# A change to a kernel

A Trainium2 kernel in Tile for eight cores. Each change is traced through the code before it is run; then its result is given, and at the end why.

## The inputs

From the reference program:

~~~python
kernel_name = 'mk_sandwich_d1_jaxref_r4_15874d'
~~~

The reference program's inputs, by name, type and shape, before any split over the cores:

~~~text
L0_attn_x: bfloat16 [4, 512, 1024]
L0_attn_w_qkv: bfloat16 [1536, 1024]
L0_attn_b_qkv: bfloat16 [1536]
L0_attn_w_o: bfloat16 [1024, 1024]
L0_attn_b_o: bfloat16 [1024]
L0_ffn_gate_w: bfloat16 [8, 1024]
L0_ffn_base_w: bfloat16 [1024, 1024]
L0_ffn_base_b: bfloat16 [1024]
L0_ffn_lora_A: bfloat16 [8, 16, 1024]
L0_ffn_lora_B: bfloat16 [8, 1024, 16]
~~~

## The kernel

This version passes the check below.

~~~python
import math
from contextlib import ExitStack
import ml_dtypes
import numpy as np
import concourse.bass as bass
import concourse.tile as tile
from concourse import mybir
from concourse.kernels.custom_comms.operand import DstId, remote_transfer
from concourse.libnrt import (
    PhysicalAddress,
    get_dma_mask_from_physical,
    logical_to_physical_core_id,
)
BF = mybir.dt.bfloat16
F32 = mybir.dt.float32
ACT = mybir.ActivationFunctionType
ALU = mybir.AluOpType
AX = mybir.AxisListType
GROUPS = [list(range(8))]
EPS = 1e-5
def input_shard_spec():
    return {
        "L0_attn_x": (("core_a", "core_b"), None, None),
        "L0_attn_w_o": (("core_a", "core_b", "hbm"), None),
        "L0_ffn_base_w": (("core_a", "core_b", "hbm"), None),
        "L0_ffn_lora_A": (("core_a", "core_b", "hbm"), None, None),
        "L0_ffn_lora_B": (None, ("core_a", "core_b", "hbm"), None),
    }
def _consts():
    p = np.arange(128)
    t = np.arange(512)
    inv = 1.0 / 10000.0 ** (np.arange(0, 32, 2, dtype=np.float32) / 32)
    ang = t[None, :].astype(np.float32) * inv[(p % 32) // 2][:, None]
    cos = np.cos(ang)
    sin = np.sin(ang) * np.where(p % 2 == 0, -1.0, 1.0)[:, None]
    perm = np.zeros((128, 128), np.float32)
    perm[p ^ 1, p] = 1.0
    ident = np.eye(128, dtype=np.float32)
    u = np.arange(896)[None, :] - 384
    above = np.where(u > p[:, None], -1e30, 0.0)
    below = np.where(u < p[:, None], -1e30, 0.0)
    sel = np.zeros((128, 128), np.float32)
    sel[0, :] = -1.0
    blk = (p[:, None] // 32 == np.arange(4)[None, :]).astype(np.float32)
    ones = np.ones((128, 128), np.float32)
    parts = [ident, perm, ones, cos, sin, blk, above, below, sel]
    return np.concatenate(parts, 1).astype(ml_dtypes.bfloat16)
C_ID, C_PERM, C_ONE, C_COS, C_SIN, C_BLK, C_END = np.cumsum(
    [0, 128, 128, 128, 512, 512, 4]
).tolist()
SAFE = 63.0
def kernel(tc, ins, outs):
    nc = tc.nc
    out = outs[0]
    x = ins["L0_attn_x"]
    w_qkv, b_qkv = ins["L0_attn_w_qkv"], ins["L0_attn_b_qkv"]
    w_o, b_o = ins["L0_attn_w_o"], ins["L0_attn_b_o"]
    gate_w = ins["L0_ffn_gate_w"]
    base_w, base_b = ins["L0_ffn_base_w"], ins["L0_ffn_base_b"]
    lora_A, lora_B = ins["L0_ffn_lora_A"], ins["L0_ffn_lora_B"]
    scale = 1.0 / math.sqrt(32.0)
    of = out.rearrange("b s d -> (b s) d")
    ctab = nc.inline_tensor(_consts(), name="ctab")
    hs_sp = nc.sync.partition_id() % 2
    hs_pl = nc.gpsimd.partition_id() % 2
    with (
        tc.sbuf_pool(name="sb", bufs=1) as sb,
        tc.psum_pool(name="ps", bufs=2) as ps,
        nc.allow_low_precision("bf16 intermediates"),
        nc.allow_non_contiguous_dma("small weights"),
        ExitStack() as es,
        ExitStack() as early,
    ):
        ea = early.enter_context(tc.sbuf_pool(name="ea", bufs=1))
        wk = early.enter_context(tc.sbuf_pool(name="wk", bufs=2))
        nc.scalar.preload_act_table_set("natural_log_exp_and_others")
        xs = ea.tile([128, 4, 1024], BF, name="xs")
        ct = sb.tile([128, C_END], BF, name="ct")
        wq = ea.tile([128, 6, 1024], BF, name="wq")
        wor = ea.tile([128, 1024], BF, name="wor")
        wbs = ea.tile([128, 1024], BF, name="wbs")
        las = ea.tile([16, 1024], BF, name="las")
        lbs = ea.tile([128, 8, 16], BF, name="lbs")
        gws = ea.tile([8, 1024], BF, name="gws")
        brq = ea.tile([1, 768], BF, name="brq")
        brow = ea.tile([1, 512], BF, name="brow")
        brows = sb.tile([128, 2, 1024], BF, name="brows")
        xo = sb.tile([128, 2, 1024], BF, name="xo")
        def load_x(t, eng):
            eng.dma_start(out=xs[:, t, :], in_=x[0, t * 128 : (t + 1) * 128, :])
        def load_q(g):
            rows = w_qkv[bass.ds(hs_sp * 512, 512), :]
            nc.sync.dma_start(
                out=wq[:, g, :],
                in_=rows.rearrange("(j g d) i -> g j d i", j=4, g=4)[g],
            )
        epst = sb.tile([128, 1], F32, name="epst")
        warm = ea.tile([128, 512], BF, name="warm")
        nc.gpsimd.memset(warm[:], 1.0)
        nc.gpsimd.memset(epst[:], EPS)
        minus = sb.tile([128, 128], F32, name="minus")
        csum = sb.tile([128, 9, 16], F32, name="csum")
        nc.gpsimd.memset(minus[:], -1.0)
        load_x(0, nc.sync)
        load_x(1, nc.scalar)
        nc.scalar.dma_start(out=ct[:, 0:C_COS], in_=ctab[:, 0:C_COS])
        load_x(2, nc.sync)
        load_x(3, nc.scalar)
        for i in range(2):
            nc.sync.dma_start(
                out=wq[:, 4 + i, :],
                in_=w_qkv[bass.ds(hs_sp * 128 + 1024 + 256 * i, 128), :],
            )
        load_q(0)
        nc.sync.dma_start(out=ct[:, C_COS:], in_=ctab[:, C_COS:C_END])
        for g in range(1, 4):
            load_q(g)
        nc.sync.dma_start(out=wor[:], in_=w_o[:, :])
        nc.sync.dma_start(out=wbs[:], in_=base_w[:, :])
        nc.sync.dma_start(
            out=xo[:],
            in_=x[0, bass.ds(hs_sp * 256, 256), :].rearrange("(t p) d -> p t d", t=2),
        )
        nc.gpsimd.dma_start(
            out=brq[:, 0:512], in_=b_qkv[bass.ds(hs_pl * 512, 512)].unsqueeze(0)
        )
        for i in range(2):
            nc.gpsimd.dma_start(
                out=brq[:, 512 + 128 * i : 640 + 128 * i],
                in_=b_qkv[bass.ds(hs_pl * 128 + 1024 + 256 * i, 128)].unsqueeze(0),
            )
        nc.gpsimd.dma_start(out=las[:], in_=lora_A[0, :, :])
        nc.gpsimd.dma_start(out=gws[:], in_=gate_w[:, :])
        nc.gpsimd.dma_start(out=lbs[:], in_=lora_B[:, :, :].rearrange("e o r -> o e r"))
        for i, b in enumerate((b_o, base_b)):
            nc.gpsimd.dma_start(
                out=brows[:, i, :], in_=b[:].unsqueeze(0).to_broadcast([128, 1024])
            )
        ident = ct[:, C_ID : C_ID + 128]
        pack_o = ea.tile([128, 1024], BF, name="pack_o")
        pack_f = ea.tile([128, 1280], BF, name="pack_f")
        ag_o = sb.tile([128, 8, 1024], BF, name="ag_o")
        ag_f9 = sb.tile([128, 9, 1280], BF, name="ag_f")
        ag_f = ag_f9[:, 0:8, :]
        low = ag_f9[:, :, 1024:1152].rearrange("p e (k r) -> p e k r", k=8)
        nc.gpsimd.memset(ag_f9[:, 8, 1024:1152], 0.0)
        xa = sb.tile([128, 4, 256], BF, name="xa")
        both = (0, 1)
        later = (
            ((4,), both), ((5,), both), ((6, 7), (0,)), ((3,), both), ((6, 7), (1,)),
        )
        pieces = (
            (((1, 2), (1,)), ((1, 2), (0,))) + later,
            (((1,), (1,)), ((1,), (0,)), ((2,), both)) + later,
        )
        gath = {
            (t, rs, ns): sb.tile(
                [128, len(rs), 512 * len(ns)], BF, name=f"gath{t}_{rs[0]}_{ns[0]}"
            )
            for t in range(2)
            for rs, ns in pieces[t]
        }
        cc = es.enter_context(
            tc.collective(
                replica_groups=GROUPS,
                shared_outs=[ag_o[:], ag_f]
                + [xa[:]]
                + [a[:] for a in gath.values()],
                sems=3 + len(gath),
            )
        )
        s_ago, s_agf = cc.sems[0:2]
        s_xa, s_out = cc.sems[2], dict(zip(gath, cc.sems[3:]))
        def mm(o, l, r, start=True, stop=True):
            nc.tensor.matmul(o, l, r, start=start, stop=stop, skip_group_check=True)
        def rsqrt(var, scl, name):
            rs = wk.tile([128, 2], F32, name="rs_" + name)
            nc.scalar.activation(
                out=rs[:, 0:1], in_=var, func=ACT.Ln, bias=epst[:], scale=scl
            )
            nc.scalar.activation(
                out=rs[:, 1:2], in_=rs[:, 0:1], func=ACT.Exp, scale=-0.5
            )
            return rs[:, 1:2]
        def ln_stats(halves, name):
            st = wk.tile([128, 2, 6], F32, name="st_" + name)
            for i, h in enumerate(halves):
                nc.vector.bn_stats(out=st[:, i, :], in_=h)
            mv = wk.tile([128, 2], F32, name="mv_" + name)
            nc.vector.bn_aggr(out=mv[:], in_=st[:].rearrange("p a b -> p (a b)"))
            return mv[:, 0:1], rsqrt(mv[:, 1:2], 1.0, name)
        kz = [ea.tile([128, 512], BF, name=f"kz{j}") for j in range(4)]
        wos = ea.tile([128, 2, 4, 128], BF, name="wos")
        iota = sb.tile([128, 8], F32, name="iota")
        xT = ea.tile([128, 8, 512], BF, name="xT")
        wqT = [ea.tile([128, 8, 128], BF, name=f"wqT{i}") for i in range(6)]
        vs = ea.tile([128, 4, 4, 33], BF, name="vs")
        bcol = sb.tile([128, 6], F32, name="bcol")
        qk = [ea.tile([128, 512], BF, name=f"qk{g}") for g in range(4)]
        sq = [ea.tile([128, 512], BF, name=f"sq{g}") for g in range(5)]
        cosT, sinT = ct[:, C_COS : C_COS + 512], ct[:, C_SIN : C_SIN + 512]
        late_evac = []
        def evac(eng, dst, src):
            if eng == "late":
                late_evac.append((dst, src))
                return
            if eng == "act":
                nc.scalar.copy(out=dst, in_=src)
            else:
                nc.vector.tensor_copy(out=dst, in_=src)
        def turn(src, dst, eng, tag="t"):
            pt = ps.tile(
                [128, 8, 128], BF, name="pt", tag=tag,
                bufs={"t": 2, "big": 3}.get(tag, 1),
            )
            for kt in range(8):
                nc.tensor.transpose(pt[:, kt, :], src(kt), ident)
            evac(eng, dst, pt[:])
        def turn_q(i, eng, tag="t"):
            turn(lambda kt: wq[:, i, kt * 128 : (kt + 1) * 128], wqT[i][:], eng, tag)
        xl, mr = {}, {}
        def stats1(t):
            mr[t] = ln_stats([xs[:, t, 0:512], xs[:, t, 512:1024]], "ln1")
        def half_stats1(t, h):
            if h == 0:
                mr[t] = wk.tile([128, 2, 6], F32, name="st_ln1")
            nc.vector.bn_stats(
                out=mr[t][:, h, :], in_=xs[:, t, h * 512 : (h + 1) * 512]
            )
            if h == 1:
                mv = wk.tile([128, 2], F32, name="mv_ln1")
                nc.vector.bn_aggr(out=mv[:], in_=mr[t][:].rearrange("p a b -> p (a b)"))
                mr[t] = mv[:, 0:1], rsqrt(mv[:, 1:2], 1.0, "ln1")
        def stats1_act(t):
            junk = wk.tile([128, 1024], BF, name="junk", bufs=1)
            acc = wk.tile([128, 3], F32, name="acc")
            nc.scalar.activation(
                out=junk[:], in_=xs[:, t, :], func=ACT.Identity, accum_out=acc[:, 0:1]
            )
            nc.scalar.mul(out=acc[:, 1:2], in_=acc[:, 0:1], mul=-1.0 / 1024)
            yield
            nc.scalar.activation(
                out=junk[:], in_=xs[:, t, :], func=ACT.Square, bias=acc[:, 1:2],
                accum_out=acc[:, 2:3],
            )
            mr[t] = acc[:, 1:2], rsqrt(acc[:, 2:3], 1.0 / 1024, "ln1")
        def norm1(t, negated=False):
            xl[t] = wk.tile([128, 1024], BF, name="xl", bufs=4)
            nc.vector.tensor_scalar(
                out=xl[t][:], in0=xs[:, t, :], scalar1=mr[t][0], scalar2=mr[t][1],
                op0=ALU.add if negated else ALU.subtract, op1=ALU.mult,
            )
        def turn_x(t, eng, tag="t"):
            turn(
                lambda kt: xl[t][:, kt * 128 : (kt + 1) * 128],
                xT[:, :, t * 128 : (t + 1) * 128], eng, tag,
            )
        def proj_mm(pq, g, h, first):
            hs = slice(h * 256, (h + 1) * 256)
            for kt in range(8):
                mm(pq[:, hs], wqT[g][:, kt, :], xT[:, kt, hs], first and kt == 0, kt == 7)
        def rope_in(pq, g, eng):
            qb = wk.tile([128, 512], BF, name="qb", bufs=3)
            if eng == "act":
                nc.scalar.activation(
                    out=qb[:], in_=pq, func=ACT.Identity, bias=bcol[:, g : g + 1]
                )
            else:
                nc.vector.tensor_scalar(
                    out=qb[:], in0=pq, scalar1=bcol[:, g : g + 1], scalar2=None,
                    op0=ALU.add,
                )
            return qb
        def rope_turn(qb):
            pr = ps.tile([128, 512], F32, name="pr", tag="t")
            mm(pr[:], ct[:, C_PERM : C_PERM + 128], qb[:])
            return pr
        def rope_cos(qb, eng):
            t1 = wk.tile([128, 512], BF, name="t1", bufs=3)
            eng.tensor_mul(out=t1[:], in0=qb[:], in1=cosT)
            return t1
        def rope_sin(pr):
            t2 = wk.tile([128, 512], BF, name="t2", bufs=3)
            nc.vector.tensor_mul(out=t2[:], in0=pr[:], in1=sinT)
            return t2
        def rope_sum(g, t1, t2, js=None):
            if g < 4:
                nc.vector.tensor_add(out=qk[g][:], in0=t1[:], in1=t2[:])
                return
            for j in js:
                r = slice(32 * j, 32 * j + 32)
                nc.vector.tensor_add(out=kz[j][r, :], in0=t1[r, :], in1=t2[r, :])
        def square(g, qb, eng=nc.gpsimd):
            eng.tensor_mul(out=sq[g][:], in0=qb[:], in1=qb[:])
        wbc = ea.tile([128, 1024], BF, name="wbc")
        def centre():
            st = wk.tile([128, 2, 6], F32, name="st_b")
            for i in range(2):
                nc.vector.bn_stats(out=st[:, i, :], in_=wbs[:, i * 512 : (i + 1) * 512])
            mv = wk.tile([128, 2], F32, name="mv_b")
            nc.vector.bn_aggr(out=mv[:], in_=st[:].rearrange("p a b -> p (a b)"))
            nc.vector.tensor_scalar(
                out=wbc[:], in0=wbs[:], scalar1=mv[:, 0:1], scalar2=None,
                op0=ALU.subtract,
            )
        def big():
            return ps.tile([128, 512], F32, name="pqb", tag="big", bufs=3)[:]
        with tc.manual_schedule(
            engines={
                mybir.EngineType.PE, mybir.EngineType.Activation,
                mybir.EngineType.DVE, mybir.EngineType.Pool,
            }
        ):
            wz = ps.tile([128, 512], F32, name="wz", tag="t")
            for i in range(12):
                mm(wz[:], warm[:, 0:128], warm[:])
            nc.gpsimd.tensor_copy(
                out=brow[:].rearrange("p (g j d) -> p g j d", j=4, g=4),
                in_=brq[:, 0:512].rearrange("p (j g d) -> p g j d", j=4, g=4),
            )
            for j in range(4):
                nc.gpsimd.memset(kz[j][:], 0.0)
            nc.gpsimd.memset(vs[:, :, :, 32], 1.0)
            nc.gpsimd.iota(
                iota[:], pattern=[[1, 8]], base=0, channel_multiplier=0,
                allow_small_or_imprecise_dtypes=True,
            )
            def idle(n):
                wz = ps.tile([128, 512], F32, name="wz", tag="t")
                for i in range(n):
                    mm(wz[:], warm[:, 0:128], warm[:])
            one = stats1_act(1)
            next(one)
            stats1(0)
            next(one, None)
            half_stats1(2, 0)
            half_stats1(2, 1)
            norm1(0)
            half_stats1(3, 0)
            turn_x(0, "act")
            half_stats1(3, 1)
            norm1(1, True)
            norm1(2)
            norm1(3)
            turn_q(4, "dve", "o0")
            turn_q(5, "late", "big")
            turn_q(0, "late", "o1")
            late_evac.reverse()
            turn_x(1, "act")
            turn_x(2, "act", "big")
            turn_x(3, "dve", "u")
            for w in late_evac:
                evac("act", *w)
            pb = ps.tile([128, 6], F32, name="pb", tag="t")
            one1 = ct[0:1, C_ONE : C_ONE + 1]
            pqk, pq0 = big(), [big(), big()]
            proj_mm(pqk, 4, 0, True)
            for g in range(4):
                mm(pb[:, g : g + 1], brow[:, g * 128 : (g + 1) * 128], one1)
            for i in range(2):
                mm(pb[:, 4 + i : 5 + i], brq[:, 512 + 128 * i : 640 + 128 * i], one1)
            nc.vector.tensor_copy(out=bcol[:], in_=pb[:])
            proj_mm(pqk, 4, 1, False)
            qbk = rope_in(pqk, 4, "act")
            t1k = rope_cos(qbk, nc.gpsimd)
            half = [slice(h * 256, (h + 1) * 256) for h in range(2)]
            qb0, t1q, t2q = (
                wk.tile([128, 512], BF, name=n, bufs=3) for n in ("qb", "t1", "t2")
            )
            def rope_half(h):
                nc.scalar.activation(
                    out=qb0[:, half[h]], in_=pq0[h][:, half[h]], func=ACT.Identity,
                    bias=bcol[:, 0:1],
                )
                yield
                nc.vector.tensor_mul(
                    out=t1q[:, half[h]], in0=qb0[:, half[h]], in1=cosT[:, half[h]]
                )
                if h == 0:
                    rope_sum(4, t1k, t2k, (0,))
                pr = ps.tile([128, 512], F32, name="pr", tag="t")
                mm(pr[:, 0:256], ct[:, C_PERM : C_PERM + 128], qb0[:, half[h]])
                nc.vector.tensor_mul(
                    out=t2q[:, half[h]], in0=pr[:, 0:256], in1=sinT[:, half[h]]
                )
                nc.vector.tensor_add(
                    out=qk[0][:, half[h]], in0=t1q[:, half[h]], in1=t2q[:, half[h]]
                )
            proj_mm(pq0[0], 0, 0, True)
            prk = rope_turn(qbk)
            proj_mm(pq0[1], 0, 1, True)
            t2k = rope_sin(prk)
            ropes = [rope_half(h) for h in range(2)]
            for r in (0, 0, 1):
                next(ropes[r], None)
            pv = ps.tile([128, 4, 128], F32, name="pv", tag="o0", bufs=1)
            def value(t):
                for kt in range(8):
                    mm(
                        pv[:, t, :], xT[:, kt, t * 128 : (t + 1) * 128],
                        wqT[5][:, kt, :], t == 0 and kt == 0, kt == 7,
                    )
            turn_q(1, "act", "o1")
            next(ropes[1], None)
            rope_sum(4, t1k, t2k, (1, 2, 3))
            square(4, qbk)
            square(0, qb0)
            turn_q(2, "dve", "u")
            turn_q(3, "dve")
            hs_pe = nc.tensor.partition_id() % 2
            value(0)
            centre()
        def project(g, cuts):
            pq = ps.tile([128, 512], F32, name="pq", tag="u", bufs=1)
            for kt in range(8):
                mm(pq[:], wqT[g][:, kt, :], xT[:, kt, :], kt == 0, kt == 7)
                if kt in cuts:
                    yield
            qb = rope_in(pq[:], g, "act")
            yield
            t1 = rope_cos(qb, nc.vector)
            yield
            yield
            rope_sum(g, t1, rope_sin(rope_turn(qb)))
            square(g, qb, nc.vector)
        def pack_out():
            for a in range(2):
                nc.gpsimd.tensor_copy(
                    out=wos[:, a, :, :].rearrange("p g (j d) -> p g j d", j=4),
                    in_=wor[:, a * 512 : (a + 1) * 512].rearrange(
                        "p (j g d) -> p g j d", j=4, g=4
                    ),
                )
            turn(
                lambda i: wos[:, i // 4, i % 4, :],
                pack_o[:].rearrange("p (a b) -> p a b", a=8), "dve",
            )
            cc.remote_dma_broadcast_einops(
                ag_o[:], pack_o[:], remote_sem=s_ago, repeat="R p f -> S p R f"
            )
            return
            yield
        def pack_small():
            pt = ps.tile([128, 8, 128], BF, name="pt", tag="t")
            for kt in range(8):
                nc.tensor.transpose(
                    pt[:, 0, kt * 16 : (kt + 1) * 16],
                    las[:, kt * 128 : (kt + 1) * 128], ident[0:16, 0:16],
                )
                nc.tensor.transpose(
                    pt[:, 2, kt * 8 : (kt + 1) * 8],
                    gws[:, kt * 128 : (kt + 1) * 128], ident[0:8, 0:8],
                )
            nc.tensor.transpose(pt[:, 1, :], lbs[:].rearrange("p e r -> p (e r)"), ident)
            nc.vector.tensor_copy(
                out=pack_f[:, 1024:1280], in_=pt[:, 0:2, :].rearrange("p a b -> p (a b)")
            )
            nc.vector.tensor_copy(
                out=low[:, 8, :, 0:8],
                in_=pt[:, 2, 0:64].rearrange("p (k e) -> p k e", k=8),
            )
            return
            yield
        def pack_base():
            turn(
                lambda kt: wbc[:, kt * 128 : (kt + 1) * 128],
                pack_f[:, 0:1024].rearrange("p (a b) -> p a b", a=8), "dve",
            )
            cc.remote_dma_broadcast_einops(
                ag_f, pack_f[:], remote_sem=s_agf, repeat="R p f -> S p R f"
            )
            cc.wait_inc(s_ago, 16, acquire=[ag_o[:]])
            cc.wait_inc(s_agf, 16, acquire=[ag_f])
            return
            yield
        nsum = sb.tile([128, 136], F32, name="nsum")
        aT = ea.tile([128, 2, 3, 256], BF, name="aT")
        aT3 = ea.tile([128, 2, 256], BF, name="aT3")
        def heads(h, g):
            return aT[:, h, g, :] if g < 3 else aT3[:, h, :]
        def head_groups(kt):
            n = (1, 1, 2, 4)[kt]
            return [tuple(range(j, j + n)) for j in range(0, 4, n)]
        def scores(q, kt, js):
            q0 = kt * 128
            w = 512 - q0
            n = len(js)
            def heads(t):
                return t[:, 0 : n * w].rearrange("p (j w) -> p j w", j=n)
            p3 = heads(wk.tile([128, 512], BF, name="pT", bufs=8))
            s3 = heads(ps.tile([128, 512], F32, name="st", tag="big", bufs=3))
            for i, j in enumerate(js):
                mm(s3[:, i, :], kz[j][:, q0 : q0 + 128], q[:, q0:512])
            nc.scalar.activation(out=p3, in_=s3, func=ACT.Exp, scale=scale)
            nc.gpsimd.affine_select(
                out=p3[:, :, 0:128], in_=p3[:, :, 0:128], pattern=[[0, n], [1, 128]],
                compare_op=ALU.is_ge, fill=0.0, base=0, channel_multiplier=-1,
            )
            return p3
        def flat(ap):
            return ap.rearrange("p a b -> p (a b)")
        def new_po():
            po = [ps.tile([128, 512], F32, name="po", tag=f"o{h}", bufs=1) for h in range(2)]
            return [t[:, 0:264].rearrange("p (t j e) -> p t j e", t=2, j=4) for t in po]
        def weigh(po, kt, js, pT):
            for i, j in enumerate(js):
                for qt in range(kt, 4):
                    mm(
                        po[qt // 2][:, qt % 2, j, 0:33],
                        pT[:, i, (qt - kt) * 128 : (qt - kt + 1) * 128],
                        vs[:, kt, j, :],
                        kt == 0 and j == 0 and qt % 2 == 0, kt == qt,
                    )
        def normalise(po, h):
            rz = wk.tile([128, 2, 4], F32, name="rz")
            am = wk.tile([128, 2, 4, 32], BF, name="am")
            nc.vector.reciprocal(out=rz[:], in_=po[h][:, :, :, 32])
            nc.vector.tensor_mul(
                out=am[:], in0=po[h][:, :, :, 0:32],
                in1=rz[:].unsqueeze(3).to_broadcast([128, 2, 4, 32]),
            )
            return am
        def flip(dst, am):
            pa = ps.tile([128, 2, 128], BF, name="pa", tag="t")
            for i in range(2):
                nc.tensor.transpose(
                    pa[:, i, :], am[:, i, :, :].rearrange("p j d -> p (j d)"), ident
                )
            nc.vector.tensor_scalar(
                out=dst, in0=pa[:].rearrange("p a b -> p (a b)"),
                scalar1=bcol[:, 5:6], scalar2=None, op0=ALU.add,
            )
        def check_norms():
            pn = ps.tile([128, 5, 4, 4], F32, name="pn", tag="u", bufs=1)
            for g in range(5):
                for t in range(4):
                    mm(
                        pn[:, g, t, :], sq[g][:, t * 128 : (t + 1) * 128],
                        ct[:, C_BLK : C_BLK + 4],
                    )
                if g % 2:
                    yield
            n2 = sb.tile([128, 2], BF, name="n2")
            nc.vector.tensor_reduce(
                out=n2[:, 0:1], in_=pn[:, 0:4, :, :].rearrange("p a b c -> p (a b c)"),
                axis=AX.X, op=ALU.max,
            )
            nc.vector.tensor_reduce(
                out=n2[:, 1:2], in_=pn[:, 4, :, :].rearrange("p b c -> p (b c)"),
                axis=AX.X, op=ALU.max,
            )
            yield
            yield
            yield
            pn2 = ps.tile([1, 2, 128], BF, name="pn2", tag="t")
            for i in range(2):
                nc.tensor.transpose(pn2[:, i, :], n2[:, i : i + 1], ident)
            nm = sb.tile([1, 2], F32, name="nm")
            nc.vector.tensor_reduce(out=nm[:], in_=pn2[:], axis=AX.X, op=ALU.max)
            bound = sb.tile([1, 1], F32, name="bound")
            nc.vector.tensor_mul(out=bound[:], in0=nm[:, 0:1], in1=nm[:, 1:2])
            nc.vector.tensor_scalar(
                out=flag[:], in0=bound[:], scalar1=(SAFE / scale) ** 2, scalar2=None,
                op0=ALU.is_gt,
            )
        flag = sb.tile([1, 1], mybir.dt.int32, name="flag")
        def half_bank(n):
            return ps.tile([128, 512], F32, name="pbo", tag=f"o{n}", bufs=1)[:]
        def wo_bias(py, ns=(0, 1)):
            for n in ns:
                mm(py[n], ident, brows[:, 0, n * 512 : (n + 1) * 512], True, False)
        def wo_part(py, lhs, half, g, last, ns):
            for n in ns:
                mm(
                    py[n].rearrange("p (r o) -> p r o", r=4), lhs,
                    ag_o[:, 4 * n : 4 * n + 4, bass.ds((half * 4 + g) * 128, 128)],
                    False, last,
                )
        def wo_own(py, t, g, ns=(0, 1)):
            ts, own = slice(t * 128, (t + 1) * 128), bass.ds(hs_pe, 1)
            lhs = aT[:, own, g, ts] if g < 3 else aT3[:, own, ts]
            wo_part(py, flat(lhs), hs_pe, g, False, ns)
        def wo_other(py, t, g, n):
            wo_part(py, xa[:, g, t * 128 : (t + 1) * 128], 1 - hs_pe, g, g == 3, (n,))
        steps = [
            (g, kt, js) for g in range(4) for kt in range(4) for js in head_groups(kt)
        ]
        def chain(*gens):
            for g in gens:
                yield from g
                yield
        extra = chain(
            project(1, (1, 3, 5)), pack_out(), project(2, (0, 1, 2, 3, 5)), pack_small(),
            project(3, (0, 1, 3, 5)), pack_base(), check_norms(),
        )
        def column_sums():
            pn = ps.tile([128, 144], F32, name="pn", tag="t")
            mm(pn[:], minus[:], csum[:].rearrange("p e r -> p (e r)"))
            nc.scalar.copy(out=nsum[:], in_=pn[:, 0:136])
        with tc.manual_schedule(
            engines={mybir.EngineType.PE, mybir.EngineType.DVE}
        ):
            pTs, pos, flips = {}, {}, []
            def step_scores(i):
                g, kt, js = steps[i]
                return scores(qk[g][:], kt, js)
            ahead, per_g = 2, len(steps) // 4
            lags = {}
            for i in range(len(steps)):
                lags.setdefault(i + max(1, 3 - i % per_g // 2), []).append(i)
            for i in range(ahead):
                pTs[i] = step_scores(i)
            for t in range(1, 4):
                value(t)
            nc.vector.tensor_copy(
                out=vs[:, :, :, 0:32], in_=pv[:].rearrange("p t (j d) -> p t j d", j=4)
            )
            def weigh_step(i):
                g, kt, js = steps[i]
                if g not in pos:
                    pos[g] = new_po()
                weigh(pos[g], kt, js, pTs.pop(i))
                if 3 in js and kt % 2:
                    flips.append(
                        (i + 5, heads(kt // 2, g), normalise(pos[g], kt // 2))
                    )
            for i in range(len(steps)):
                if i + ahead < len(steps):
                    pTs[i + ahead] = step_scores(i + ahead)
                if i == len(steps) - 2:
                    unsafe = nc.values_load(flag[:], min_val=0, max_val=1)
                for s in lags.pop(i, ()):
                    weigh_step(s)
                    if s == len(steps) - 4:
                        py0 = [
                            ps.tile([128, 512], F32, name="py0", tag=tag, bufs=bufs)[:]
                            for tag, bufs in (("u", 1), ("big", 3))
                        ]
                        wo_bias(py0, (0,))
                        wo_own(py0, 0, 0, (0,))
                        wo_own(py0, 0, 1, (0,))
                next(extra, None)
                while flips and flips[0][0] <= i:
                    flip(*flips.pop(0)[1:])
            for _ in extra:
                pass
            assert len(flips) == 1
            flip(*flips.pop()[1:])
            wo_bias(py0, (1,))
            py1 = [big()]
            wo_bias(py1, (0,))
            weigh_step(len(steps) - 1)
            assert not pTs and len(flips) == 1
            wo_own(py0, 0, 0, (1,))
            wo_own(py0, 0, 1, (1,))
            wo_own(py0, 0, 2, (0,))
            flip(*flips[0][1:])
            wo_own(py0, 0, 2, (1,))
        def safe_attention():
            cs = flat(wq[:, 4:6, :])[:, 0:1920]
            nc.sync.dma_start(out=cs, in_=ctab[:, C_END:])
            mT = ea.tile([128, 512], BF, name="mT")
            mpad = ea.tile([128, 128], BF, name="mpad")
            nc.gpsimd.memset(mpad[:], 0.0)
            zero = ea.tile([128, 132], BF, name="zero")
            nc.gpsimd.memset(zero[:], 0.0)
            qa = flat(wq[:, 0:2, :]).rearrange("p (g q) -> p g q", g=4)
            ka = flat(wq[:, 2:4, :]).rearrange("p (g q) -> p g q", g=4)
            for i in range(4):
                nc.gpsimd.tensor_copy(out=qa[:, i, :], in_=qk[i][:])
                nc.gpsimd.tensor_copy(out=ka[:, i, :], in_=kz[i][:])
            aTs = flat(xs[:, 0:2, :]).rearrange("p (h g q) -> p h g q", h=2, g=4)
            qg = ea.tile([128, 512], BF, name="qg")
            kj = ea.tile([128, 512], BF, name="kj")
            vj = ea.tile([128, 4, 33], BF, name="vj")
            m32 = ea.tile([128, 1], F32, name="m32")
            junk = ea.tile([128, 512], BF, name="sjunk")
            sm = ea.tile([128, 512], F32, name="sm")
            pj = ea.tile([128, 512], BF, name="pj")
            rz = ea.tile([128, 4], F32, name="srz")
            am = ea.tile([128, 4, 4, 32], BF, name="sam")
            with tc.For_i(0, 4, 1) as g:
                nc.gpsimd.tensor_copy(out=qg[:], in_=flat(qa[:, bass.ds(g, 1), :]))
                with tc.For_i(0, 4, 1) as j:
                    nc.gpsimd.tensor_copy(out=kj[:], in_=flat(ka[:, bass.ds(j, 1), :]))
                    nc.gpsimd.tensor_copy(
                        out=vj[:], in_=vs[:, :, bass.ds(j, 1), :].rearrange(
                            "p t a e -> p t (a e)"
                        ),
                    )
                    with tc.For_i(0, 4, 1) as qt:
                        s = ps.tile([128, 512], F32, name="s", tag="t")
                        mm(s[:], qg[:, bass.ds(qt * 128, 128)], kj[:])
                        nc.vector.tensor_tensor_reduce(
                            out=junk[:], in0=s[:],
                            in1=cs[:, bass.ds(384 - qt * 128, 512)],
                            scale=1.0, scalar=-3e38, op0=ALU.add, op1=ALU.max,
                            accum_out=m32[:],
                        )
                        nc.gpsimd.tensor_copy(out=mpad[:, 0:1], in_=m32[:])
                        pm = ps.tile([128, 128], BF, name="pm", tag="o0", bufs=1)
                        nc.tensor.transpose(pm[:], mpad[:], ident)
                        nc.scalar.copy(out=mT[:, bass.ds(qt * 128, 128)], in_=pm[:])
                    po = ps.tile([128, 4, 33], F32, name="spo", tag="big", bufs=3)
                    mm(flat(po[:]), ident, zero[:])
                    with tc.For_i(0, 4, 1) as kt:
                        s = ps.tile([128, 512], F32, name="s", tag="t")
                        mm(s[:], kj[:, bass.ds(kt * 128, 128)], qg[:], True, False)
                        mm(s[:], cs[:, 1792:1920], mT[:], False, True)
                        nc.vector.tensor_add(
                            out=sm[:], in0=s[:],
                            in1=cs[:, bass.ds(1280 - kt * 128, 512)],
                        )
                        nc.scalar.activation(
                            out=pj[:], in_=sm[:], func=ACT.Exp, scale=scale
                        )
                        for t in range(4):
                            mm(
                                po[:, t, :], pj[:, t * 128 : (t + 1) * 128],
                                flat(vj[:, bass.ds(kt, 1), :]), False, True,
                            )
                    nc.vector.reciprocal(out=rz[:], in_=po[:, :, 32])
                    nc.vector.tensor_mul(
                        out=am[:, :, bass.ds(j, 1), :].rearrange("p t a e -> p t (a e)"),
                        in0=po[:, :, 0:32],
                        in1=rz[:].unsqueeze(2).to_broadcast([128, 4, 32]),
                    )
                pa = ps.tile([128, 4, 128], BF, name="pa", tag="o1", bufs=1)
                for t in range(4):
                    nc.tensor.transpose(
                        pa[:, t, :], am[:, t, :, :].rearrange("p j d -> p (j d)"), ident
                    )
                nc.scalar.activation(
                    out=aTs[:, :, bass.ds(g, 1), :].rearrange("p h a b -> p h (a b)"),
                    in_=flat(pa[:]).rearrange("p (h b) -> p h b", h=2),
                    func=ACT.Identity, bias=bcol[:, 5:6],
                )
            nc.scalar.copy(out=aT[:], in_=aTs[:, :, 0:3, :])
            nc.scalar.copy(out=aT3[:], in_=aTs[:, :, 3, :])
        with tc.If(unsafe > 0):
            safe_attention()
            wo_bias(py0)
            for g in range(3):
                wo_own(py0, 0, g)
        for arm in tc.SwitchCoreId([mybir.EngineType.Pool], n=128):
            rank = arm.logical % 8
            base = arm.logical - rank
            dst = logical_to_physical_core_id(
                base + (rank ^ 1), arm.node_id_4, trn_type="TRN2"
            )
            pa = PhysicalAddress.from_phys(dst)
            free = get_dma_mask_from_physical(arm.pa.phys, dst)
            engines = [e for e in range(16) if free >> e & 1]
            other = ~rank & 1
            cc.remote_dma_fused(
                [
                    remote_transfer(
                        dst_ids=[DstId(rid=pa.rid, pnc=pa.pnc)],
                        dma_engine_mask=sum(1 << e for e in engines[lo:hi]),
                        remote_sem=s_xa.sem,
                        src=src,
                        dst=flat(xa[:, g0:g1, :]),
                    )
                    for lo, hi, g0, g1, src in (
                        (0, 12, 0, 3, flat(aT[:, other, :, :])),
                        (12, 16, 3, 4, aT3[:, other, :]),
                    )
                ]
            )
        cc.wait_inc(s_xa, 16, acquire=[xa[:]])
        def store(ob, t):
            cols = [slice(n * 512, (n + 1) * 512) for n in range(2)]
            for arm in tc.SwitchCoreId(
                [mybir.EngineType.Pool, mybir.EngineType.SP]
                + [mybir.EngineType.Activation] * t,
                n=128,
            ):
                rank = arm.logical % 8
                phys = [
                    logical_to_physical_core_id(
                        arm.logical - rank + r, arm.node_id_4, trn_type="TRN2"
                    )
                    for r in range(8)
                ]
                masks = [get_dma_mask_from_physical(p, phys[0]) for p in phys]
                if rank:
                    pa = PhysicalAddress.from_phys(phys[0])
                    for n in (1, 0) if rank in (1, 2, 4) else (0, 1):
                        rs, ns = next(p for p in pieces[t] if rank in p[0] and n in p[1])
                        at = ns.index(n) * 512
                        cc.remote_dma_fused(
                            [
                                remote_transfer(
                                    dst_ids=[DstId(rid=pa.rid, pnc=pa.pnc)],
                                    dma_engine_mask=masks[rank],
                                    remote_sem=s_out[t, rs, ns].sem,
                                    src=ob[n][:],
                                    dst=gath[t, rs, ns][
                                        :, rs.index(rank), at : at + 512
                                    ],
                                )
                            ]
                        )
                else:
                    for n in (1, 0):
                        (nc.scalar if t else nc.sync).dma_start(
                            out=of[t * 128 : (t + 1) * 128, cols[n]], in_=ob[n][:]
                        )
                    for rs, ns in pieces[t]:
                        got = gath[t, rs, ns]
                        sent = sum(bin(masks[r]).count("1") for r in rs)
                        cc.wait_inc(s_out[t, rs, ns], len(ns) * sent, acquire=[got[:]])
                        nc.sync.dma_start(
                            out=out[:, :, ns[0] * 512 : (ns[-1] + 1) * 512].rearrange(
                                "b s d -> (b s) d"
                            ).rearrange("(r t p) d -> p r t d", t=2, p=128)[
                                :, rs[0] : rs[-1] + 1, t, :
                            ],
                            in_=got[:],
                        )
        pys = [py0, py1]
        c = [{}, {}]
        def rstd_of(var, bias, name):
            rs = wk.tile([128, 2], F32, name="rs_" + name)
            nc.scalar.activation(out=rs[:, 0:1], in_=var, func=ACT.Ln, bias=bias)
            nc.scalar.activation(
                out=rs[:, 1:2], in_=rs[:, 0:1], func=ACT.Exp, scale=-0.5
            )
            return rs
        def stats(parts, name):
            st = wk.tile([128, 2, 6], F32, name="st_" + name)
            for i, h in enumerate(parts):
                nc.vector.bn_stats(out=st[:, i, :], in_=h)
            mv = wk.tile([128, 2], F32, name="mv_" + name)
            nc.vector.bn_aggr(out=mv[:], in_=st[:].rearrange("p a b -> p (a b)"))
            return mv
        def stats_y(t):
            c[t]["mv1"] = stats(pys[t], "lny")
            c[t]["rs1"] = rstd_of(c[t]["mv1"][:, 1:2], epst[:], "lny")
        def residual(t, n):
            if n == 0:
                c[t]["x1"] = wk.tile([128, 1024], BF, name="x1")
            ns = slice(n * 512, (n + 1) * 512)
            if t or n:
                yb = wk.tile([128, 512], BF, name="yb")
                nc.scalar.mul(out=yb[:], in_=pys[t][n], mul=c[t]["rs1"][:, 1:2])
                nc.vector.tensor_add(out=c[t]["x1"][:, ns], in0=yb[:], in1=xo[:, t, ns])
            else:
                nc.vector.scalar_tensor_tensor(
                    out=c[t]["x1"][:, ns], in0=pys[t][n], scalar=c[t]["rs1"][:, 1:2],
                    in1=xo[:, t, ns], op0=ALU.mult, op1=ALU.add,
                )
        def shifted(t):
            x1p = c[t]["x1p"] = wk.tile([128, 1024], BF, name="x1p")
            nc.gpsimd.tensor_scalar(
                out=x1p[:], in0=c[t]["x1"][:], scalar1=c[t]["ps1"][:], scalar2=None,
                op0=ALU.add,
            )
        def turn_x1(t, ns=(0, 1)):
            if 0 in ns:
                c[t]["x2T"] = [
                    wk.tile([128, 4, 128], BF, name=f"x2T{n}") for n in range(2)
                ]
            x2T = c[t]["x2T"]
            for n in ns:
                pt = ps.tile([128, 4, 128], BF, name="pt", tag="t")
                for i in range(4):
                    kt = 4 * n + i
                    nc.tensor.transpose(
                        pt[:, i, :], c[t]["x1"][:, kt * 128 : (kt + 1) * 128], ident
                    )
                nc.scalar.copy(out=x2T[n][:], in_=pt[:])
        def x2(t, kt):
            return c[t]["x2T"][kt // 4][:, kt % 4, :]
        def small(shape, dt, name):
            return ps.tile(shape, dt, name=name, tag="t")
        def small_mm(t):
            pl = c[t]["pl"] = small([128, 144], F32, "pl")
            for kt in range(8):
                mm(
                    pl[:].rearrange("p (e r) -> p e r", e=9), x2(t, kt),
                    low[:, :, kt, :], kt == 0, kt == 7,
                )
        def stats_x(t):
            x1 = c[t]["x1"]
            mv = c[t]["mv2"] = stats([x1[:, 0:512], x1[:, 512:1024]], "ln2")
            rs = c[t]["rs2"] = rstd_of(mv[:, 1:2], epst[:], "ln2")
            sd = wk.tile([128, 1], F32, name="sd")
            nc.scalar.activation(out=sd[:], in_=rs[:, 0:1], func=ACT.Exp, scale=0.5)
            dg = c[t]["dg"] = wk.tile([128, 128], BF, name="dg")
            nc.scalar.mul(out=dg[:], in_=ident, mul=sd[:])
            e2 = c[t]["e2"] = wk.tile([128, 1], F32, name="e2")
            nc.vector.tensor_scalar(
                out=e2[:], in0=mv[:, 1:2], scalar1=EPS, scalar2=EPS,
                op0=ALU.add, op1=ALU.mult,
            )
            ps1 = c[t]["ps1"] = wk.tile([128, 1], F32, name="ps1")
            nc.vector.tensor_scalar(
                out=ps1[:], in0=c[t]["mv1"][:, 0:1], scalar1=c[t]["rs1"][:, 1:2],
                scalar2=-1.0, op0=ALU.mult, op1=ALU.mult,
            )
        def route(t):
            pc = wk.tile([128, 136], F32, name="pc")
            nc.vector.scalar_tensor_tensor(
                out=pc[:], in0=nsum[:], scalar=c[t]["mv2"][:, 0:1], in1=c[t]["pl"][:, 0:136],
                op0=ALU.mult, op1=ALU.add,
            )
            c[t]["pc"] = pc
        def weights(t):
            lg = c[t]["pc"][:, 128:136]
            mx = wk.tile([128, 8], F32, name="mx")
            nc.vector.max(out=mx[:], in_=lg)
            gsc = wk.tile([128, 4], F32, name="gsc")
            nc.vector.tensor_sub(out=gsc[:, 0:1], in0=mx[:, 1:2], in1=mx[:, 0:1])
            nc.scalar.activation(
                out=gsc[:, 1:2], in_=gsc[:, 0:1], func=ACT.Exp,
                scale=c[t]["rs2"][:, 1:2],
            )
            ix = wk.tile([128, 8], mybir.dt.uint32, name="ix")
            nc.vector.max_index(out=ix[:], in_max=mx[:], in_values=lg)
            c[t]["route"] = gsc, ix
        def mix(t):
            pc = c[t]["pc"]
            gsc, ix = c[t]["route"]
            ixf = wk.tile([128, 2], F32, name="ixf")
            nc.vector.tensor_copy(out=ixf[:], in_=ix[:, 0:2])
            nc.vector.tensor_scalar(
                out=gsc[:, 2:3], in0=gsc[:, 1:2], scalar1=0.5, scalar2=0.5,
                op0=ALU.mult, op1=ALU.add,
            )
            wf = wk.tile([128, 2, 8], F32, name="wf")
            nc.vector.tensor_scalar(
                out=wf[:, 1, :], in0=iota[:], scalar1=ixf[:, 1:2],
                scalar2=gsc[:, 1:2], op0=ALU.is_equal, op1=ALU.mult,
            )
            nc.vector.reciprocal(out=gsc[:, 3:4], in_=gsc[:, 2:3])
            nc.vector.scalar_tensor_tensor(
                out=wf[:, 0, :], in0=iota[:], scalar=ixf[:, 0:1], in1=wf[:, 1, :],
                op0=ALU.is_equal, op1=ALU.add,
            )
            hs = c[t]["hs"] = wk.tile([128, 8, 16], BF, name="hs")
            nc.vector.scalar_tensor_tensor(
                out=hs[:], in0=pc[:, 0:128].rearrange("p (e r) -> p e r", e=8),
                scalar=gsc[:, 3:4],
                in1=wf[:, 0, :].unsqueeze(2).to_broadcast([128, 8, 16]),
                op0=ALU.mult, op1=ALU.mult,
            )
        def base_mm(t, n, kts=range(8)):
            if "pf" not in c[t]:
                c[t]["pf"] = [half_bank(i) for i in range(2)] if t else [
                    ps.tile([128, 512], F32, name="pf", tag=tag, bufs=bufs)[:]
                    for tag, bufs in (("big", 3), ("u", 1))
                ]
            pf = c[t]["pf"]
            o3 = pf[n].rearrange("p (r o) -> p r o", r=4)
            for kt in kts:
                mm(
                    o3, x2(t, kt),
                    ag_f[:, 4 * n : 4 * n + 4, kt * 128 : (kt + 1) * 128], kt == 0, False,
                )
        def turn_h(t):
            ph = small([128, 128], BF, "ph")
            nc.tensor.transpose(ph[:], c[t]["hs"][:].rearrange("p e r -> p (e r)"), ident)
            hT = c[t]["hT"] = wk.tile([128, 128], BF, name="hT")
            nc.scalar.copy(out=hT[:], in_=ph[:])
        def bias_mm(t, n):
            mm(
                c[t]["pf"][n], c[t]["dg"][:],
                brows[:, 1, n * 512 : (n + 1) * 512], False, False,
            )
        def lora_mm(t, n):
            mm(
                c[t]["pf"][n].rearrange("p (r o) -> p r o", r=4), c[t]["hT"][:],
                ag_f[:, 4 * n : 4 * n + 4, 1152:1280], False, True,
            )
        def stats_f(t):
            mv = stats(c[t]["pf"], "lnf")
            rs = c[t]["rsf"] = wk.tile([128, 2], F32, name="rs_lnf")
            k2 = wk.tile([128, 2], F32, name="k2")
            nc.scalar.activation(
                out=rs[:, 0:1], in_=mv[:, 1:2], func=ACT.Ln, bias=c[t]["e2"][:]
            )
            nc.scalar.mul(out=k2[:, 0:1], in_=mv[:, 0:1], mul=-1.0)
            nc.scalar.activation(
                out=rs[:, 1:2], in_=rs[:, 0:1], func=ACT.Exp, scale=-0.5
            )
            nc.scalar.mul(out=k2[:, 1:2], in_=k2[:, 0:1], mul=rs[:, 1:2])
            c[t]["k"] = k2[:, 1:2]
            pc1 = c[t]["pc1"] = wk.tile([128, 512], BF, name="pc1")
            nc.vector.tensor_scalar(
                out=pc1[:], in0=c[t]["pf"][1], scalar1=mv[:, 0:1], scalar2=None,
                op0=ALU.subtract,
            )
        def last(t, between=lambda: None):
            pf, x1p, rs = (c[t][i] for i in ("pf", "x1p", "rsf"))
            on = wk.tile([128, 512], BF, name="on")
            ob = [wk.tile([128, 512], BF, name=f"ob{n}") for n in range(2)]
            nc.scalar.activation(
                out=on[:], in_=pf[0], func=ACT.Identity, scale=rs[:, 1:2],
                bias=c[t]["k"],
            )
            nc.vector.scalar_tensor_tensor(
                out=ob[1][:], in0=c[t]["pc1"][:], scalar=rs[:, 1:2],
                in1=x1p[:, 512:1024], op0=ALU.mult, op1=ALU.add,
            )
            between()
            nc.vector.tensor_add(out=ob[0][:], in0=on[:], in1=x1p[:, 0:512])
            return ob
        manual = {
            mybir.EngineType.PE, mybir.EngineType.Activation, mybir.EngineType.DVE,
        }
        with tc.manual_schedule(engines=manual):
            nc.vector.tensor_reduce(
                out=csum[:], in_=low.rearrange("p e k r -> p e r k"), axis=AX.X,
                op=ALU.add,
            )
            py1.append(half_bank(1))
            wo_bias(py1, (1,))
            wo_own(py1, 1, 0)
            wo_own(py0, 0, 3)
            for n in range(2):
                for g in range(4):
                    wo_other(py0, 0, g, n)
            column_sums()
            for g in range(1, 4):
                wo_own(py1, 1, g)
            for g in range(2):
                wo_other(py1, 1, g, 0)
        early.close()
        wk = late = es.enter_context(
            tc.sbuf_pool(name="late", bufs=2, reuse_waits="tile")
        )
        with tc.manual_schedule(engines=manual):
            stats_y(0)
            residual(0, 0)
            residual(0, 1)
            turn_x1(0, (0,))
            for g in (2, 3):
                wo_other(py1, 1, g, 0)
            turn_x1(0, (1,))
            for g in range(4):
                wo_other(py1, 1, g, 1)
            small_mm(0)
            stats_x(0)
            shifted(0)
            stats_y(1)
            route(0)
            weights(0)
            mix(0)
            residual(1, 0)
            residual(1, 1)
            base_mm(0, 0)
            bias_mm(0, 0)
            base_mm(0, 1, range(4))
            turn_h(0)
            base_mm(0, 1, range(4, 6))
            lora_mm(0, 0)
            turn_x1(1)
            base_mm(0, 1, range(6, 8))
            stats_x(1)
            shifted(1)
            bias_mm(0, 1)
            lora_mm(0, 1)
            small_mm(1)
            stats_f(0)
            base_mm(1, 0)
            route(1)
            ob = last(0, lambda: weights(1))
            mix(1)
            bias_mm(1, 0)
            base_mm(1, 1, range(6))
            turn_h(1)
            base_mm(1, 1, range(6, 8))
            lora_mm(1, 0)
            bias_mm(1, 1)
            lora_mm(1, 1)
        store(ob, 0)
        with tc.manual_schedule(engines=manual):
            stats_f(1)
            ob = last(1)
        store(ob, 1)
~~~

## The check

Each version is built for the chip and then run in the instruction-level simulator with its race detector on. The run must end, and the outputs must be finite and agree with the reference within bounds. A version can fail by a data race, a semaphore race, a deadlock, NaN or inf, wrong values, a read of memory that it has not written, or a refusal by the build. The simulator fills memory that was never written with NaN and refuses most reads of bytes that still belong to an earlier tile. Tile gives a tile its slot at its first write; tiles of one tag take their slots in the order in which the code first writes them, while other ready work may be reordered; a deadlock over slots is found when the kernel is built.

## Change 1, to the kernel above

~~~diff
--- before.py
+++ after.py
@@ -197,7 +197,8 @@
         vs = ea.tile([128, 4, 4, 33], BF, name="vs")
         bcol = sb.tile([128, 6], F32, name="bcol")
         qk = [ea.tile([128, 512], BF, name=f"qk{g}") for g in range(4)]
-        sq = [ea.tile([128, 512], BF, name=f"sq{g}") for g in range(5)]
+        sq = [ea.tile([128, 512], BF, name=f"sq{i}") for i in range(2)]
+        qm = ea.tile([128, 512], BF, name="qm")
         cosT, sinT = ct[:, C_COS : C_COS + 512], ct[:, C_SIN : C_SIN + 512]
         late_evac = []
         def evac(eng, dst, src):
@@ -290,8 +291,14 @@
             for j in js:
                 r = slice(32 * j, 32 * j + 32)
                 nc.vector.tensor_add(out=kz[j][r, :], in0=t1[r, :], in1=t2[r, :])
-        def square(g, qb, eng=nc.gpsimd):
-            eng.tensor_mul(out=sq[g][:], in0=qb[:], in1=qb[:])
+        def square(i, v, eng):
+            eng.tensor_mul(out=sq[i][:], in0=v[:], in1=v[:])
+        def largest(g, qb):
+            nc.gpsimd.tensor_tensor(
+                out=qm[:], in0=qb[:], in1=(qb0 if g == 1 else qm)[:], op=ALU.abs_max
+            )
+            if g == 3:
+                square(0, qm, nc.vector)
         wbc = ea.tile([128, 1024], BF, name="wbc")
         def centre():
             st = wk.tile([128, 2, 6], F32, name="st_b")
@@ -403,8 +410,7 @@
             turn_q(1, "act", "o1")
             next(ropes[1], None)
             rope_sum(4, t1k, t2k, (1, 2, 3))
-            square(4, qbk)
-            square(0, qb0)
+            square(1, qbk, nc.gpsimd)
             turn_q(2, "dve", "u")
             turn_q(3, "dve")
             hs_pe = nc.tensor.partition_id() % 2
@@ -422,7 +428,7 @@
             yield
             yield
             rope_sum(g, t1, rope_sin(rope_turn(qb)))
-            square(g, qb, nc.vector)
+            largest(g, qb)
         def pack_out():
             for a in range(2):
                 nc.gpsimd.tensor_copy(
@@ -531,23 +537,18 @@
                 scalar1=bcol[:, 5:6], scalar2=None, op0=ALU.add,
             )
         def check_norms():
-            pn = ps.tile([128, 5, 4, 4], F32, name="pn", tag="u", bufs=1)
-            for g in range(5):
+            pn = ps.tile([128, 2, 4, 4], F32, name="pn", tag="u", bufs=1)
+            for i in range(2):
                 for t in range(4):
                     mm(
-                        pn[:, g, t, :], sq[g][:, t * 128 : (t + 1) * 128],
+                        pn[:, i, t, :], sq[i][:, t * 128 : (t + 1) * 128],
                         ct[:, C_BLK : C_BLK + 4],
                     )
-                if g % 2:
-                    yield
+            yield
             n2 = sb.tile([128, 2], BF, name="n2")
             nc.vector.tensor_reduce(
-                out=n2[:, 0:1], in_=pn[:, 0:4, :, :].rearrange("p a b c -> p (a b c)"),
-                axis=AX.X, op=ALU.max,
-            )
-            nc.vector.tensor_reduce(
-                out=n2[:, 1:2], in_=pn[:, 4, :, :].rearrange("p b c -> p (b c)"),
-                axis=AX.X, op=ALU.max,
+                out=n2[:], in_=pn[:].rearrange("p i t j -> p i (t j)"), axis=AX.X,
+                op=ALU.max,
             )
             yield
             yield
~~~

### Trace

1. The hunks in order.
   - Hunk 1: `sq` goes from five [128,512] bf16 tiles to two (`sq0`, `sq1`), and a new `qm` [128,512] bf16 joins pool `ea`.
   - Hunk 2: `square(g, qb, eng)` becomes `square(i, v, eng)`. The new `largest(g, qb)` does an `abs_max` on GpSimd into `qm`, and at `g == 3` squares `qm` into `sq[0]` on VectorE.
   - Hunk 3: the two squares after `rope_sum(4, ...)` become `square(1, qbk, nc.gpsimd)`; `square(0, qb0)` is gone.
   - Hunk 4: `project` ends with `largest(g, qb)`.
   - Hunk 5: `check_norms` has `pn` [128,2,4,4] in tag "u", eight matmuls instead of twenty, one yield where there were two, and a single reduction into `n2[:]`.

2. Space. Five 1024-byte tiles per partition become three (`sq0`, `sq1`, `qm`). Pool `ea` shrinks by 2 KiB per partition, so no space question arises.

3. Names and call sites. `qb0` is bound later by `qb0, t1q, t2q = (wk.tile(...) ...)`, in `kernel`'s own scope. `largest` is a closure first called from `project(1)`, when the `extra` chain runs in the second schedule block, so the name is bound by then. The remaining `square` calls pass `(1, qbk, nc.gpsimd)` and `(0, qm, nc.vector)`, matching the new signature. `sq` is otherwise read only in `check_norms`, with indices 0 and 1. `safe_attention` copies `qk` and `kz`, never `sq`.

4. Is `qm` read before it is written? By trip:
   - g=1: out `qm`, inputs `qb` (project 1) and `qb0`; `qm` is not read.
   - g=2: inputs `qb` and `qm`.
   - g=3: the same, then `sq[0] = qm*qm`.

   `chain(project(1,...), pack_out(), project(2,...), ..., project(3,...))` fixes that order. `qb0` has both halves written: `for r in (0, 0, 1): next(ropes[r], None)` emits the activation of half 0, the rest of half 0, then the activation of half 1. Every byte of `qb0` has a writer before g=1.

5. In-place use of `qm` at g=2 and g=3. Output and `in1` are the same access pattern, elementwise, so each element is read at its own address. Could consecutive Pool instructions race on `qm`? The Trainium skill's GPSIMD page warns that a Pool instruction may read stale bytes when a *different* core wrote them in the previous one. Here core k reads and writes only its own partitions 16k..16k+15, and Tile tracks the read-after-write on `qm` besides. The DVE square reads `qm` written by Pool; that cross-engine edge is tracked too.

6. Slots of tag "qb" (bufs=3). Writes in order: `qbk` slot 0, `qb0` slot 1, project 1 slot 2, project 2 slot 0, project 3 slot 1. Project 2 needs `qbk` released; its readers are `rope_cos`, `rope_turn` and `square(1, qbk)`, all traced in the first block. Project 3 needs `qb0` released, and the life of `qb0` is now longer: its last reader is `largest(1, qb)`. That instruction is traced at the end of project 1, before project 3's `rope_in`, and needs only project 1's `qb` and `qb0`. Nothing it waits for sits behind project 3, so no slot cycle forms.

7. Engine order in the second block: PE and DVE are manual, Pool and Activation are not. The DVE square at g=3 now waits for Pool's third `abs_max`. Could Pool be held by something that needs a later DVE instruction? Its other work there includes `affine_select` on `p3`, fed by an Activation exp on scores, the `wos` copies for `pack_out`, and the two `cc.remote_dma_broadcast_einops` sends, of `pack_o` and `pack_f`. The scores come from earlier PE instructions reading `qk` and `kz`, whose DVE writes precede. `rope_sum(3)` is emitted before `largest(3)`, so group 3's scores do not hang on the square either. The result is at most a DVE stall.

8. Operand legality. `largest` has SBUF bf16 operands on all three sides, all starting at partition 0; no PSUM is touched on GpSimd. The Trainium skill does not say which ALU operations GpSimd takes in a tensor_tensor, so `abs_max` there is the one operand choice no printed rule settles; no printed line forbids it. The DVE square has both inputs on the same tile, hence the same quadrant.

9. `pn` in `check_norms`. Eight matmuls write [128,4] fp32 outputs into one bank, 32 columns in all, each with start and stop. The Trainium skill's PSUM page says a first matmul clears the bank's bits, not its data, so the earlier groups keep their values; nothing accumulates. All 32 columns are written before the reduction. `"p i t j -> p i (t j)"` gives [128,2,16]; axis X reduces to [128,2], the shape of `n2[:]`. Column 0 is q, column 1 is k, as the later product `nm[:,0:1] * nm[:,1:2]` expects.

10. Does the lost yield move the flag past its read? `steps` has 11 per group, 44 in all. Advances used:
    - project(1): 3+3 yields plus chain's 1 = 7;
    - pack_out: 1, total 8;
    - project(2): 5+3+1 = 9, total 17;
    - pack_small: 18;
    - project(3): 4+3+1 = 8, total 26;
    - pack_base: 27;
    - check_norms: 1+3+1 = 5, total 32 (formerly 33).

    `flag` is written in advance 32, at i=31. `values_load(flag[:])` comes at i=42, eleven steps later in program order.

11. Tag "u" (bufs=1) and tag "t". `pn` is first written at i=27, after project 3's `pq`, which `rope_in` frees. The next "u" tile is `py0`, reached at s=40, on trip 41; `pn` has been reduced by then. `pn2` moves one step earlier among the "t" tiles, but its transposes and the DVE reduction that reads them stay adjacent in code, as each flip's do. No "t" tile is left waiting on a later one.

12. Value of the bound. The sum over d of max over g of q² is at least every group's own norm, so the test stays conservative: the exp without a maximum is used no more freely than before. For q and k elements near unit size, the q side is roughly 130 and the k side 70, giving about 9000 against (63·√32)² ≈ 127000. Input magnitudes are not printed. A larger bound could only select `safe_attention`, which computes the same attention with a row maximum and rebuilds `py0`.

13. Weighing. Names, slots, write order, yields and shapes all close. The riskiest new access is the long-lived read of `qb0` on Pool while its slot awaits project 3; the fixed order of `chain(...)` plus Tile's tracking of accessors closes it. What remains is the acceptance of `abs_max` on GpSimd. The forecast is a pass.

Verdict before the run: it passes the check (chance of passing: 82 in 100).

### Result

The version was refused by the build.

~~~text
AssertionError: tensor_tensor on nc.gpsimd: abs_max with in0 dt.bfloat16, in1 dt.bfloat16 and out dt.bfloat16 has no Pool-engine datapath: with a floating-point out the Pool engine runs only pow, or add, subtract and mult on floating-point inputs (neuron-cc: NCC_IBIR766 "the Pool engine only supports pow/add/subtract/mult for float TensorTensor", or NCC_IXCG966 / NCC_IXCG083 when in0 is a 32- or 64-bit integer); use nc.vector.tensor_tensor
~~~

## Trying a fix

Steps 8 and 13 left `abs_max` on GpSimd open; the message settles it: bfloat16 in0, in1 and out leave Pool only pow, add, subtract and mult. The maximum in `largest` needs VectorE. The Pool `tensor_mul` in `square(1, qbk, nc.gpsimd)` is a mult and stays.

~~~diff
--- before.py
+++ after.py
@@ -295,5 +295,5 @@
             eng.tensor_mul(out=sq[i][:], in0=v[:], in1=v[:])
         def largest(g, qb):
-            nc.gpsimd.tensor_tensor(
+            nc.vector.tensor_tensor(
                 out=qm[:], in0=qb[:], in1=(qb0 if g == 1 else qm)[:], op=ALU.abs_max
             )
~~~

VectorE is the engine that the message names for this operation. All operands start at partition 0 in SBUF, and `qm` is updated at its own addresses. In the manual DVE order each maximum follows its `rope_sum`, and the third precedes the square. `qb0` is read before project 3 needs its slot, so no slot cycle forms. The merged reduction into `n2[:]`, which the refusal may have hidden, is the remaining risk; its shapes agree. Chance of passing: 88 in 100.

The patched version stopped with an error in the simulator.

~~~text
concourse.bass_interp.WorkerFailure: Worker process crashed during simulation: 1 (exit code 1), 2 (exit code 1), 3 (exit code 1), 4 (exit code 1), 5 (exit code 1), 6 (exit code 1), 7 (exit code 1), 8 (exit code 1)
Worker 1 raised NotImplementedError: DVE TensorTensor out=[dt.bfloat16@qm_198_set:[[512, 128], [1, 512]]] in=[dt.bfloat16@qb_527_set:[[512, 128], [1, 512]], dt.bfloat16@qb_363_set:[[512, 128], [1, 512]]] op=AluOpType.abs_max  update:S[DVE_88]++1 layer=timed_kernel: abs_max has no VectorE implementation on trn2 (neuron-cc rejects it); use GpSimd
(The other workers' errors are in this exception's `raised`, and on stderr.)
~~~

### A second try, on top of the first

The Pool refusal is gone, but the first patch fell short: it rested on that message's advice to use VectorE, and the simulator now says that `abs_max` has no VectorE implementation on trn2. Worker 1 stopped at the first call, with `qb_527`, `qb_363` and out `qm_198`. The text's "use GpSimd" is closed by the build's first message, so a TensorTensor `abs_max` has no engine here; the change's `op=ALU.abs_max` set this off. Only other worker errors are left out. The repair has to supply the largest square per element without that operation. The square of the largest magnitude equals the largest square, so `largest` can square each `qb` and keep a running `max` in `sq[0]`, started from `qb0` at `g == 1`. The two `sq` tiles and eight matmuls of `check_norms` stay.

~~~diff
--- before.py
+++ after.py
@@ -295,9 +295,10 @@
             eng.tensor_mul(out=sq[i][:], in0=v[:], in1=v[:])
         def largest(g, qb):
+            if g == 1:
+                square(0, qb0, nc.vector)
+            nc.vector.tensor_mul(out=qm[:], in0=qb[:], in1=qb[:])
             nc.vector.tensor_tensor(
-                out=qm[:], in0=qb[:], in1=(qb0 if g == 1 else qm)[:], op=ALU.abs_max
-            )
-            if g == 3:
-                square(0, qm, nc.vector)
+                out=sq[0][:], in0=sq[0][:], in1=qm[:], op=ALU.max
+            )
         wbc = ea.tile([128, 1024], BF, name="wbc")
         def centre():
~~~

`sq[0]` is written from `qb0` before the first `max` reads it, and the chain's order puts all three updates before `check_norms`. Squares use the multiply that already ran on VectorE; the merge uses plain `max` on bf16 in SBUF. No tile is added, and `qb0` is still released before project 3 writes its slot. The risks are a tensor_tensor `max` that no printed line shows in use, and the merged reduction, which no run has reached yet. Chance of passing: 91 in 100.

The patched version passed the check.

The run confirms that the patched version builds, ends and gives outputs within bounds, now with a `max` on VectorE and the merged reduction into `n2[:]`; it was not run on a chip. The patch cures the fault, and the two `sq` tiles and eight matmuls stay. It gives up the single late square and the Pool placement of the maximum. The first try's "needs VectorE" is false of `abs_max`, which VectorE does not have on trn2; the plain `max` runs there.

## Why change 1 failed

The build's message is the source of the Pool rule: a floating-point `tensor_tensor` there is limited to four operations, and no maximum is among them. The simulator's message adds the VectorE rule: that engine has no `abs_max` on trn2 either. Before the change every square for the norm check was a `tensor_mul`, legal on both engines, and its maxima were taken only by `nc.vector.tensor_reduce`.

On a chip. The build refuses this version, so no program exists and nothing reaches a chip.

The trace in hindsight. Step 8 reached the right instruction and left it at "no printed line forbids it". That treats a missing rule as permission. The code gave a warning. Every Pool compute instruction in the passing kernel is a memset, copy, iota, `affine_select`, multiply, or a `tensor_scalar` with `ALU.add`. No maximum runs there, `ALU.max` appears only under `nc.vector`, and `abs_max` appears nowhere. The change was the first use of that operation on any engine, so moving it to VectorE in the first try left the same kind of question open.

Step 13 named `abs_max` as the remaining question, yet called the long-lived `qb0` read the riskiest access and left the forecast at a pass. The recounts of step 10 hold: 11 steps per group, 44 in all, and advance 32 for `flag`. So does the threshold of step 12, 127008, given as about 127000. The patched version bears out the shapes of step 9, since its `pn` and its reduction are those of the change.

To carry over. When a change puts a new ALU operation on a GpSimd `tensor_tensor`, check that operation against the engine's own list: with a floating-point out it is only pow, add, subtract and mult. Legal memory and dtypes do not settle it. Before moving the operation to another engine, check that engine too: `abs_max` in a `tensor_tensor` has no VectorE implementation on trn2.
